# A change to a kernel

A Trainium2 kernel in raw Bass. Each change is traced through the code before it is run; then its result is given, and at the end why.

## The inputs

From the reference program:

~~~python
kernel_name = 'mk_decoder_postln_d4_seqx_r8_1b4884'
~~~

The reference program's inputs, by name, type and shape:

~~~text
x: float32 [128, 64, 128]
ctx_1024: float32 [128, 64, 128]
mask_BxS2_ik0: int32 [128, 64]
mask_Bx1xSxS2_bk0: bool [128, 1, 64, 64]
L0_attn_gate_w: float32 [128, 8]
L0_attn_gate_b: float32 [8]
L0_attn_w1: float32 [8, 128, 512]
L0_attn_b1: float32 [8, 512]
L0_attn_w2: float32 [8, 512, 128]
L0_attn_b2: float32 [8, 128]
L0_xattn_Wq: float32 [128, 128]
L0_xattn_bq: float32 [128]
L0_xattn_Wk: float32 [128, 128]
L0_xattn_bk: float32 [128]
L0_xattn_Wv: float32 [128, 128]
L0_xattn_bv: float32 [128]
L0_ffn_W1: float32 [512, 128]
L0_ffn_b1: float32 [512]
L0_ffn_W2: float32 [128, 512]
L0_ffn_b2: float32 [128]
L1_attn_Wq: float32 [128, 128]
L1_attn_Wk: float32 [128, 128]
L1_attn_Wv: float32 [128, 128]
L1_attn_Wo: float32 [128, 128]
L1_attn_lambda_q1: float32 [8]
L1_attn_lambda_k1: float32 [8]
L1_attn_lambda_q2: float32 [8]
L1_attn_lambda_k2: float32 [8]
L1_xattn_W_q: float32 [128, 128]
L1_xattn_W_k: float32 [128, 128]
L1_xattn_W_v: float32 [128, 128]
L1_xattn_b_v: float32 [128]
L1_xattn_W_o: float32 [128, 128]
L1_xattn_b_o: float32 [128]
L1_ffn_router_w: float32 [32, 128]
L1_ffn_router_b: float32 [32]
L1_ffn_weights1: float32 [32, 128, 32]
L1_ffn_bias1: float32 [32, 32]
L1_ffn_weights2: float32 [32, 32, 128]
L1_ffn_bias2: float32 [32, 128]
L2_attn_Wq: float32 [128, 128]
L2_attn_Wk: float32 [64, 128]
L2_attn_Wv: float32 [64, 128]
L2_attn_Wo: float32 [128, 128]
L2_attn_bo: float32 [128]
L2_xattn_q_w: float32 [128, 128]
L2_xattn_q_b: float32 [128]
L2_xattn_k_w: float32 [128, 128]
L2_xattn_k_b: float32 [128]
L2_xattn_v_w: float32 [128, 128]
L2_xattn_v_b: float32 [128]
L2_ffn_dw_kernel: float32 [128, 1, 3]
L2_ffn_dw_bias: float32 [128]
L2_ffn_pw_w: float32 [128, 128]
L2_ffn_pw_b: float32 [128]
L2_ffn_router_w: float32 [8, 128]
L2_ffn_router_b: float32 [8]
L2_ffn_expert_w: float32 [8, 128, 128]
L2_ffn_expert_b: float32 [8, 128]
L2_ffn_out_w: float32 [128, 128]
L2_ffn_out_b: float32 [128]
L2_ffn_norm_w: float32 [128]
L2_ffn_ff_down_w: float32 [32, 128]
L2_ffn_ff_down_b: float32 [32]
L2_ffn_ff_up_w: float32 [128, 32]
L2_ffn_ff_up_b: float32 [128]
L3_attn_W_qkva: float32 [384, 128]
L3_attn_gamma: float32 [128]
L3_xattn_Wq: float32 [128, 128]
L3_xattn_bq: float32 [128]
L3_xattn_Wk: float32 [128, 128]
L3_xattn_bk: float32 [128]
L3_xattn_Wv: float32 [128, 128]
L3_xattn_bv: float32 [128]
L3_xattn_Wo: float32 [128, 128]
L3_xattn_bo: float32 [128]
L3_ffn_wg: float32 [128, 8]
L3_ffn_W1: float32 [8, 128, 512]
L3_ffn_b1: float32 [8, 512]
L3_ffn_W2: float32 [8, 512, 128]
L3_ffn_b2: float32 [8, 128]
~~~

## The kernel

This version passes the check below. Parts that the changes do not touch are left out, as marked.

~~~python
import math
from contextlib import ExitStack
import numpy as np
import concourse.bass as bass
from concourse import mybir
N_SUBLAYERS = tuple(range(1, 13))
ALU = mybir.AluOpType
ACT = mybir.ActivationFunctionType
F32 = mybir.dt.float32
I32 = mybir.dt.int32
U8 = mybir.dt.uint8
U32 = mybir.dt.uint32
AX_X = mybir.AxisListType.X
B, S, D = 128, 64, 128
TOKENS = B * S
TILE = 128
TILES = TOKENS // TILE
CHUNK = 512
# ... lines 19 to 29 left out
class Step:
    def __init__(self, i, u, per):
        self.i, self.u, self.per = i, u, per
    def shift(self, k):
        q, u = divmod(self.u + k, self.per)
        return Step(self.i + q if q else self.i, u, self.per)
    @property
    def n(self):
        return self.i * self.per + self.u
    @property
    def exists(self):
        return not isinstance(self.i, int) or self.i >= 0
    def inside(self, count):
        return not isinstance(self.i, int) or 0 <= self.n < count
SCRATCH = {}
def hold(eng):
    reg = SCRATCH[eng.engine]
    if eng.engine == mybir.EngineType.SP:
        eng.reg_add(reg, reg, 1)
        eng.reg_alu(reg, reg, 1, ALU.min)
    else:
        eng.reg_alu(reg, reg, 1, ALU.bitwise_or)
def done(step, times=1, extra=0):
    return step.n * times + times + extra
def nth(step, per, m):
    return step.n * per + m
def landed(step, dmas=1):
    n = step.n // 2 if isinstance(step.i, int) else step.i * (step.per // 2) + step.u // 2
    return (n + 1) * (16 * dmas)
class StepCount:
    def __init__(self, step, per):
        self.step, self.per, self.k = step, per, 0
    def next(self):
# ... lines 63 to 75 stand in the diff
        def sb(name, shape, dt=F32):
            return ctx.enter_context(nc.sbuf_tensor(name, shape, dt))
        self.x_tok = sb("x_tok", [128, TILES, D])
        self.x_T = sb("x_T", [128, TOKENS])
        self.ident = sb("ident", [128, 128])
        self.ones = sb("ones", [128, 128])
        self.minus_half = sb("minus_half", [128, 8])
        self.headmask = sb("headmask", [128, 8])
# ... lines 84 to 93 left out
class Tail:
    def __init__(self, net, sb, sem, final):
        self.net, self.final = net, final
# ... lines 97 to 103 left out
        self.summed = sem("resid_summed")
# ... lines 105 to 109 left out
        self.xT_ready = sem("ln_out_transposed")
        self.xT_copied = sem("ln_out_T_copied")
# ... lines 112 to 123 left out
    def inverse_std(self, pool, t):
# ... lines 125 to 135 left out
    def normalise(self, dve, t):
        p = t.u % 2
        dve.wait_ge(self.rstd_done, done(t))
        if t.shift(-2).exists:
            dve.wait_ge(self.stored[t.shift(-2).u % 2], landed(t.shift(-2), self.stores))
        if not self.final:
            if t.shift(-2).exists:
                dve.wait_ge(self.xT_ready, done(t.shift(-2)))
        dve.tensor_scalar(self.xn[:, p, :], self.r[:, p, :], self.mv[:, p, 0:1], self.rstd[:, p, 0:1],
                          ALU.subtract, ALU.mult).then_inc(self.normed, 1)
    def transpose(self, pe, t, bank):
        if self.final:
            return
        pe.wait_ge(self.normed, done(t))
        if t.shift(-1).exists:
            pe.wait_ge(self.xT_copied, done(t.shift(-1)))
        pe.transpose(bank, self.xn[:, t.u % 2, :], self.net.ident[:, :]).then_inc(self.xT_ready, 1)
    def copy_transposed(self, act, t, bank):
        if self.final:
            return
        act.wait_ge(self.xT_ready, done(t))
        if t.shift(-2).exists:
            act.wait_ge(self.stored[t.shift(-2).u % 2], landed(t.shift(-2), self.stores))
        act.activation(self.xT[:, t.u % 2, :], bank, ACT.Copy).then_inc(self.xT_copied, 1)
    def store(self, sp, t):
# ... lines 161 to 173 left out
def attention(net, final, name, wq, wk, wv, dv=HD, bq=None, bk=None, bv=None, wo=None, bo=None,
# ... lines 175 to 177 left out
    with ExitStack() as ctx:
        def sb(what, shape, dt=F32):
            return ctx.enter_context(nc.sbuf_tensor(f"{name}_{what}", shape, dt))
        def sem(what):
            return net.semaphore(f"{name}_{what}")
        def bank(what):
            return ctx.enter_context(nc.psum_tensor(f"{name}_{what}", [128, 512], F32))
        wq_s, wk_s = sb("wq", [128, 128]), sb("wk", [128, 128])
        wv_s = sb("wv", [128, 2, 8 * dv])
        bq_s, bk_s, bv_s = sb("bq", [128, 1]), sb("bk", [128, 1]), sb("bv", [128, 1])
        wqs_s, wks_s = sb("wq_swapped", [128, 128]), sb("wk_swapped", [128, 128])
        wo_s = sb("wo", [128, 128])
# ... lines 190 to 213 left out
        if rope:
            for dst, src in ((wqs_s, wq), (wks_s, wk)):
                for r in range(2):
                    loads.append((dst[:, :].rearrange("p (n r) -> p n r", r=2)[:, :, r],
                                  src.rearrange("p (n r) -> p n r", r=2)[:, :, 1 - r]))
# ... lines 219 to 223 left out
            loads.append((bias_const[:, :], dram[mask[1]]))
        x_in = sb("x_in", [128, 2, D])
# ... lines 226 to 234 stand in the diff
        maxima = sb("maxima", [128, HEADS])
        probs_T = sb("probs_T", [128, 8, TILE])
        recip = sb("recip", [128, HEADS])
        o_heads = sb("o_heads", [128, HEADS, dv])
        o_T = sb("o_T", [128, TILE])
        if lambdas is not None:
            o_diff, o_sq = sb("o_diff", [128, 8, dv]), sb("o_sq", [128, 8, dv])
            o_norm = sb("o_norm", [128, 8, dv])
# ... lines 243 to 252 left out
        n_loads = 1 + cross + (2 if mask and mask[1] == "keys" else 0) + (1 if mask and mask[1] == "full" else 0)
        score_bank = [bank("scores0"), bank("scores1")]
        qk_bank = bank("qk_ps")
        v_bank = bank("v_ps")
# ... lines 257 to 259 left out
        oT_ps, y_ps, xT_ps = tail_bank[:, 0:128], tail_bank[:, 128:256], tail_bank[:, 256:384]
        tail = Tail(net, sb, sem, final)
        weights = sem("weights_loaded")
# ... lines 263 to 269 stand in the diff
        max_done = sem("max_done")
        shifted = [sem("scores0_shifted"), sem("scores1_shifted")]
# ... lines 272 to 276 left out
        O_STEPS = 1 if lambdas is None else 6
        o_ready = sem("output_ready")
        ms_ready, ms_eps_done, rms_done = sem("ms_ready"), sem("ms_eps_done"), sem("rms_done")
        oT_ready, oT_copied, y_ready = sem("oT_ready"), sem("oT_copied"), sem("y_ready")
        biased, mask_ready, mask_step = sem("residual_biased"), sem("mask_ready"), sem("mask_step")
# ... lines 282 to 287 stand in the diff
            @block.sync
            def _(sp):
                for dst, src in loads:
                    with nc.allow_non_contiguous_dma(reason="weights, once"):
                        sp.dma_start(dst, src).then_inc(weights, 16)
                def load_operands(t):
# ... lines 294 to 300 stand in the diff
                            sp.wait_ge(mask_ready, done(before))
                            hold(sp)
                    sp.dma_start(xT_in[:, p, :], net.x_T[:, tile_cols(t)]).then_inc(loaded[p], 16)
                    if cross:
                        sp.dma_start(cT_in[:, p, :], dram["ctx_T"][:, tile_cols(t)]).then_inc(loaded[p], 16)
                    if mask and mask[1] == "keys":
                        for b in range(2):
                            sp.dma_start(mask_in[64 * b:64 * b + 64, p, :],
                                         dram["mask_keys"][bass.ds(t.n * 2 + b, 1), :].to_broadcast([64, S]))\
                                .then_inc(loaded[p], 16)
                    if mask and mask[1] == "full":
                        sp.dma_start(mask_in[:, p, :], dram["mask_full"][bass.ds(t.n * TILE, TILE), :])\
                            .then_inc(loaded[p], 16)
                def load_residual(t):
                    p = t.u % 2
                    if t.shift(-2).exists:
# ... lines 317 to 356 stand in the diff
                    for g in range(2):
                        if t.shift(-1).exists:
                            if mask is None:
                                pe.wait_ge(shifted[g], done(t.shift(-1)))
                            else:
                                pe.wait_ge(bounded_s, done(t.shift(-1), 2, g - 1))
# ... lines 363 to 370 stand in the diff
                    for g in range(2):
                        pe.wait_ge(exped[g], done(t))
                        if t.shift(-1).exists:
                            pe.wait_ge(turned_copied[g], done(t.shift(-1)))
                        for k in range(4):
                            h = 8 * g + 2 * k
                            last = pe.transpose(pT_bank[g][:, 128 * k:128 * k + 128],
                                                probs[:, t.u % 2, h:h + 2, :].rearrange("p h j -> p (h j)"),
                                                net.ident[:, :])
                        last.then_inc(turned[g], 1)
                def mix_values(t):
                    for g in range(2):
                        pe.wait_ge(turned_copied[g], done(t))
                    pe.wait_ge(v_copied, done(t, 2))
                    if lambdas is None:
                        if t.shift(-1).exists:
                            pe.wait_ge(o_ready, done(t.shift(-1)))
# ... lines 388 to 390 left out
                    for b in range(2):
                        for k in range(8):
                            last = pe.matmul(o_bank[64 * b:64 * b + 64, W2 * k:W2 * k + W2],
# ... lines 394 to 433 stand in the diff
                act.wait_ge(consts, 1)
                if lambdas is not None:
# ... lines 436 to 459 stand in the diff
                        if t.shift(-1).exists:
                            act.wait_ge(mixed, done(t.shift(-1)))
                        act.activation(probs_T[:, 4 * g:4 * g + 4, :].rearrange("p k t -> p (k t)"), pT_bank[g][:, :],
                                       ACT.Copy).then_inc(turned_copied[g], 1)
                def exponentials(t):
                    for g in range(2):
                        act.wait_ge(shifted[g], done(t))
# ... lines 467 to 497 stand in the diff
                if lambdas is not None:
                    dve.tensor_tensor(lam_prod[:, :, :], lam_in[:, 0::2, :], lam_in[:, 1::2, :], ALU.mult)\
# ... lines 500 to 509 left out
                def rope_products(t):
                    dve.wait_ge(projected, done(t))
                    if t.shift(-1).exists:
                        dve.wait_ge(qk_copied, done(t.shift(-1)))
                    dve.tensor_tensor(qk_parts[:, :, :].rearrange("p a t -> p (a t)"), qk_bank[:, :],
                                      table[:, :, :, :].rearrange("p a b s -> p (a b s)"), ALU.mult)\
                        .then_inc(rope_mult, 1)
                def shift_scores(t):
# ... lines 518 to 520 left out
                    for g in range(2):
                        heads = slice(8 * g, 8 * g + 8)
                        dve.wait_ge(scored[g], done(t))
                        src = score_bank[g][:, :].rearrange("p (h j) -> p h j", h=8)
                        if mask is not None:
# ... lines 526 to 530 left out
                            dve.tensor_tensor(bounded[:, heads, :], src, m, ALU.add if mask[0] == "add" else ALU.min)\
                                .then_inc(bounded_s, 1)
                            dve.wait_ge(bounded_s, done(t, 2, g - 1))
                            src = bounded[:, heads, :]
# ... lines 535 to 541 left out
                def heads_output(t):
# ... lines 543 to 549 left out
                    if lambdas is None:
                        if t.shift(-1).exists:
                            dve.wait_ge(oT_ready if wo is not None else tail.summed, done(t.shift(-1)))
                        dve.tensor_tensor(o_heads[:, :, :], o_ps[:, :, 0:dv], per_head.to_broadcast([128, HEADS, dv]),
                                          ALU.mult).then_inc(o_ready, 1)
                        return
                    odd = recip[:, :].rearrange("p (k r) -> p k r", r=2)[:, :, 1]
                    dve.tensor_scalar(odd, odd, neg_lam[:, 1:2], None, ALU.mult).then_inc(o_steps, 1)
                    dve.wait_ge(o_steps, steps.next())
                    hold(dve)
                    dve.tensor_tensor(o_heads[:, :, :], o_ps[:, :, 0:dv], per_head.to_broadcast([128, HEADS, dv]),
                                      ALU.mult).then_inc(o_steps, 1)
# ... lines 562 to 567 left out
                    dve.tensor_tensor(o_sq[:, :, :], o_diff[:, :, :], o_diff[:, :, :], ALU.mult).then_inc(o_steps, 1)
# ... lines 569 to 576 left out
                    if t.shift(-1).exists:
                        dve.wait_ge(oT_ready, done(t.shift(-1)))
                    dve.tensor_tensor(o_norm[:, :, :], o_diff[:, :, :],
                                      rms_inv[:, :].rearrange("p (k o) -> p k o", o=1).to_broadcast([128, 8, dv]),
                                      ALU.mult).then_inc(o_ready, 1)
                def residual(t):
                    p = t.u % 2
                    if wo is not None:
                        dve.wait_ge(y_ready, done(t))
                    if row is not None:
                        dve.wait_ge(biased, done(t))
# ... lines 588 to 619 stand in the diff
                flat = v_blocks[:, :, :, :, :].rearrange("p a b k w -> p (a b k) w")
                pool.memset(flat, 0.0).then_inc(mask_step, 1)
                pool.wait_ge(mask_step, 1)
                pool.memset(flat[0:64, :, dv:dv + 1], 1.0).then_inc(mask_step, 1)
                pool.wait_ge(mask_step, 2)
                pool.memset(flat[64:128, :, 2 * dv + 1:2 * dv + 2], 1.0).then_inc(consts, 1)
# ... lines 626 to 647 stand in the diff
                        pool.wait_ge(loaded[t.u % 2], landed(t, n_loads))
                        hold(pool)
# ... lines 650 to 652 left out
                        if mask[1] == "keys":
                            pool.tensor_scalar(mask_one[:, p, :], mask_in[:, p, :], 0.0, -3.3e38, ALU.is_gt, ALU.mult)\
# ... lines 655 to 662 left out
                def bias_residual(t):
                    p = t.u % 2
                    if row is not None:
                        pool.wait_ge(x_loaded[t.u % 2], landed(t))
                        hold(pool)
                        if t.shift(-2).exists:
                            pool.wait_ge(tail.summed, done(t.shift(-2)))
                            hold(pool)
                        pool.tensor_tensor(x_res[:, p, :], x_in[:, p, :], add_row[:, :], ALU.add).then_inc(biased, 1)
                def rms(t):
# ... lines 673 to 677 left out
                    pool.tensor_scalar(ms_eps[:, :], ms[:, :], 1.0 / (dv * keep), 1e-5 / keep, ALU.mult, ALU.add)\
                        .then_inc(ms_eps_done, 1)
                    pool.wait_ge(ms_eps_done, done(t))
                    hold(pool)
                    if t.shift(-1).exists:
# ... lines 683 to 710 stand in the diff
        self.weights = self.sem("weights_loaded")
        self.loads = []
    def sb(self, what, shape, dt=F32):
        return self.ctx.enter_context(self.nc.sbuf_tensor(f"{self.name}_{what}", shape, dt))
    def sem(self, what):
        return self.net.semaphore(f"{self.name}_{what}")
    def bank(self, what):
        return self.ctx.enter_context(self.nc.psum_tensor(f"{self.name}_{what}", [128, 512], F32))
    def load(self, what, shape, src, view=None):
# ... lines 720 to 724 left out
    def start_loads(self, eng):
        for dst, src in self.loads:
            with self.nc.allow_non_contiguous_dma(reason="weights, once"):
                eng.dma_start(dst, src).then_inc(self.weights, 16)
    def await_weights(self, eng):
        eng.wait_ge(self.weights, 16 * len(self.loads))
class ChunkInput:
    def __init__(self, sub, cross=False):
        self.sub, self.net = sub, sub.net
        self.x = sub.sb("x_in", [128, 2, PER, D])
        self.xT = sub.sb("xT_in", [128, 2, CHUNK])
        self.cT = sub.sb("cT_in", [128, 2, CHUNK]) if cross else None
        self.loaded = [sub.sem("chunk_loaded_even"), sub.sem("chunk_loaded_odd")]
        self.dmas = 3 if cross else 2
    def load(self, sp, c, used):
# ... lines 740 to 744 left out
        sp.dma_start(self.x[:, p, :, :], self.net.x_tok[:, bass.ds(c.n * PER, PER), :]).then_inc(self.loaded[p], 16)
# ... lines 746 to 750 left out
class ChunkTail:
    def __init__(self, sub, final, summed=None):
        self.net, self.final = sub.net, final
        sb, sem = sub.sb, sub.sem
# ... lines 755 to 761 left out
        self.summed, self.sums = summed if summed else (sem("resid_summed"), 1)
# ... lines 763 to 767 left out
        self.xT_ready = sem("ln_out_transposed")
        self.xT_copied = sem("ln_out_T_copied")
# ... lines 770 to 782 left out
    def inverse_std(self, pool, c):
        p = c.u % 2
        pool.wait_ge(self.moments_done, done(c))
        hold(pool)
        pool.tensor_scalar(self.ve[:, :], self.mv[:, p, :, 1], LN_EPS, None, ALU.add).then_inc(self.ve_done, 1)
        pool.wait_ge(self.ve_done, done(c))
        hold(pool)
        pool.tensor_tensor(self.rstd[:, p, :], self.ve[:, :], self.net.minus_half[:, 0:PER], ALU.pow)\
            .then_inc(self.rstd_done, 1)
    def normalise(self, dve, c):
# ... lines 793 to 803 left out
    def transpose(self, pe, c, bank):
        if self.final:
            return
        pe.wait_ge(self.normed, done(c))
        if c.shift(-1).exists:
            pe.wait_ge(self.xT_copied, done(c.shift(-1)))
        for k in range(PER):
            last = pe.transpose(bank[:, TILE * k:TILE * k + TILE], self.xn[:, c.u % 2, k, :], self.net.ident[:, :])
        last.then_inc(self.xT_ready, 1)
    def copy_transposed(self, act, c, bank):
        if self.final:
            return
        act.wait_ge(self.xT_ready, done(c))
        if c.shift(-2).exists:
            act.wait_ge(self.stored[c.shift(-2).u % 2], landed(c.shift(-2), self.stores))
        act.activation(self.xT[:, c.u % 2, :], bank[:, :], ACT.Copy).then_inc(self.xT_copied, 1)
    def store(self, sp, c):
# ... lines 821 to 838 left out
def chunk_loop(eng, body):
    def turn(i):
        for u in range(2):
            body(Step(i, u, 2))
# ... lines 843 to 849 left out
        def body(c):
            if c.shift(-1).inside(CHUNKS):
                tail.store(sp, c.shift(-1))
            if c.shift(2).inside(CHUNKS):
                inp.load(sp, c.shift(2), used)
# ... lines 855 to 864 left out
        sb, self.steps = sub.sb, sub.sem("router_steps")
# ... lines 866 to 875 left out
    def rank(self, dve, steps, got, bias=None):
# ... lines 877 to 927 left out
def moe(net, final, name, gate_w, w1, b1, w2, b2, gelu, gate_b=None, top=1):
    nc, dram = net.nc, net.dram
    E = EXPERTS
    with ExitStack() as ctx:
        sub = Sublayer(net, ctx, name)
        sb, sem, bank = sub.sb, sub.sem, sub.bank
# ... lines 934 to 940 left out
        if top == 1:
            before = sub.load("before", [128, 128], dram["c_before"])
# ... lines 943 to 964 left out
        tail = ChunkTail(sub, final, (out_added, E))
        SHIFTED, RUN, MIXED = (5, 11, 17) if top == 1 else (5, None, 12)
        R = MIXED
        with nc.Block() as block:
            stream(sub, block, inp, tail, [(started, 1), (hid_ready, E * FB)])
            @block.tensor
            def _(pe):
# ... lines 972 to 981 left out
                def output(c, e):
# ... lines 983 to 1069 left out
            def _(dve):
# ... lines 1071 to 1074 left out
                def route(c):
# ... lines 1076 to 1078 left out
                    got = route_bank[:, 0:PER * E].rearrange("p (k e) -> p k e", k=PER)
# ... lines 1080 to 1147 left out
def ternary_ffn(net, final, name):
    nc, dram = net.nc, net.dram
    with ExitStack() as ctx:
        sub = Sublayer(net, ctx, name)
        sb, sem, bank = sub.sb, sub.sem, sub.bank
# ... lines 1153 to 1161 left out
        inp, tail = ChunkInput(sub), ChunkTail(sub, final)
# ... lines 1163 to 1167 left out
        hid_ready, hid_done, y_ready, biased = sem("hid_ready"), sem("hid_done"), sem("y_ready"), sem("biased")
# ... lines 1169 to 1202 left out
                def body(c):
                    for b in range(FB):
                        act.wait_ge(hid_ready, nth(c, FB, b + 1))
                        if c.shift(-2).exists:
                            act.wait_ge(y_ready, done(c.shift(-2)))
                        act.activation(hid[:, c.u % 2, b, :], hid_bank[b][:, :], ACT.Gelu, bias=b1_s[:, b:b + 1])\
                            .then_inc(hid_done, 1)
                    if c.shift(-2).inside(CHUNKS):
                        tail.copy_transposed(act, c.shift(-2), xT_bank)
# ... lines 1212 to 1252 left out
                def body(c):
                    p = c.u % 2
                    dve.wait_ge(y_ready, done(c))
                    dve.wait_ge(biased, done(c))
                    if c.shift(-2).exists:
                        dve.wait_ge(tail.normed, done(c.shift(-2)))
                    dve.tensor_tensor(tail.r[:, p, :, :], per_tile(y_bank[p][:, :]), x_res[:, p, :, :], ALU.add)\
                        .then_inc(tail.summed, 1)
                    tail.moments(dve, c)
                    tail.normalise(dve, c)
# ... lines 1263 to 1277 left out
def moe_small(net, final, name):
    nc, dram = net.nc, net.dram
    E, KB = 32, 8
    with ExitStack() as ctx:
        sub = Sublayer(net, ctx, name)
        sb, sem, bank = sub.sb, sub.sem, sub.bank
# ... lines 1284 to 1298 left out
        inp, tail = ChunkInput(sub), ChunkTail(sub, final)
# ... lines 1300 to 1303 left out
        hid_ready, hid_done, y_ready = sem("hid_ready"), sem("hid_done"), sem("y_ready")
        R = 7
        with nc.Block() as block:
# ... lines 1307 to 1360 left out
                def body(c):
                    for b in range(KB):
                        act.wait_ge(hid_ready, nth(c, KB, b + 1))
                        if c.shift(-1).exists:
                            act.wait_ge(y_ready, done(c.shift(-1)))
                        act.activation(hid[:, b, :], hid_bank[b % 3][:, :], ACT.Relu, bias=b1_s[:, b:b + 1])\
                            .then_inc(hid_done, 1)
                    if c.shift(-1).inside(CHUNKS):
                        tail.copy_transposed(act, c.shift(-1), xT_bank)
# ... lines 1370 to 1372 left out
            def _(dve):
# ... lines 1374 to 1410 left out
                def residual(c):
# ... lines 1412 to 1420 left out
                def body(c):
                    if c.shift(-1).inside(CHUNKS):
                        tail.normalise(dve, c.shift(-1))
                    if c.shift(1).inside(CHUNKS):
                        route(c.shift(1))
                    residual(c)
# ... lines 1427 to 1432 left out
def gated_scan(net, final, name):
    nc, dram = net.nc, net.dram
    with ExitStack() as ctx:
        sub = Sublayer(net, ctx, name)
        sb, sem, bank = sub.sb, sub.sem, sub.bank
# ... lines 1438 to 1443 left out
        inp, tail = ChunkInput(sub), ChunkTail(sub, final)
# ... lines 1445 to 1447 left out
        xs_T, xs_copied, projected = sem("xsT_ready"), sem("xsT_copied"), sem("projected")
        gated, s_steps, y_ready = sem("gate_ready"), sem("scan_steps"), sem("y_ready")
# ... lines 1450 to 1545 left out
                def body(c):
                    pool.wait_ge(n_steps, nth(c, 4, 3))
                    hold(pool)
                    if c.shift(-1).exists:
                        pool.wait_ge(n_steps, nth(c.shift(-1), 4, 4))
                        hold(pool)
                    pool.tensor_tensor(inv[:, :], ss_max[:, :], net.minus_half[:, 0:PER], ALU.pow).then_inc(inverted, 1)
                    tail.inverse_std(pool, c)
                chunk_loop(pool, body)
def conv_moe(net, final, name):
# ... lines 1556 to 1561 left out
    with ExitStack() as ctx:
        sub = Sublayer(net, ctx, name)
        sb, sem, bank = sub.sb, sub.sem, sub.bank
# ... lines 1565 to 1590 left out
        inp, tail = ChunkInput(sub), ChunkTail(sub, final)
# ... lines 1592 to 1605 left out
        with nc.Block() as block:
# ... lines 1607 to 1708 left out
            def _(dve):
# ... lines 1710 to 1782 left out
                first = first_chunks()[0]
# ... lines 1784 to 1817 left out
def single_head(net, final, name):
# ... lines 1819 to 1822 left out
    with ExitStack() as ctx:
        sub = Sublayer(net, ctx, name)
        sb, sem, bank = sub.sb, sub.sem, sub.bank
        w_s = [sub.load(k, [128, D], op(k)) for k in ("Wq", "Wk", "Wv")]
        b_s = [sub.load(k, [128, 1], op(k).rearrange("(p o) -> p o", o=1)) for k in ("bq", "bk")]
        bv = sub.row("bv", op("bv"), D)
        qk = [sb("q_T", [128, CHUNK]), sb("k_T", [128, CHUNK])]
# ... lines 1830 to 1835 left out
        inp, tail = ChunkInput(sub, cross=True), ChunkTail(sub, final)
        qk_bank, v_bank, score_bank = [bank("q_ps"), bank("k_ps")], bank("v_ps"), bank("scores")
        pT_bank, o_bank, xT_bank = bank("pT"), bank("o_ps"), bank("xT")
        cleared, projected, copied = sem("cleared"), sem("projected"), sem("projections_copied")
        scored, shift_steps, exped = sem("scores_ready"), sem("shift_steps"), sem("probs_ready")
        turned, turned_copied, mixed = sem("probs_transposed"), sem("probs_T_copied"), sem("values_mixed")
        sum_steps, biased = sem("sum_steps"), sem("biased")
        with nc.Block() as block:
            stream(sub, block, inp, tail, [(biased, 1), (projected, 1)])
            @block.tensor
            def _(pe):
                sub.await_weights(pe)
                def scores(c):
# ... lines 1849 to 1890 left out
            def _(act):
                sub.await_weights(act)
                act.wait_ge(cleared, 1)
                def copy_projected(c):
# ... lines 1895 to 2013 left out
def build_program(nc, dram):
    with ExitStack() as ctx:
        net = Net(nc, ctx, dram)
        loaded, set_up = nc.alloc_semaphore("stream_loaded"), nc.alloc_semaphore("set_up")
        for eng in (nc.tensor, nc.vector, nc.gpsimd, nc.sync):
# ... lines 2019 to 2035 left out
        def halves(m, dv=HD):
# ... lines 2037 to 2081 left out
        for eng in (nc.tensor, nc.vector, nc.gpsimd, nc.sync):
# ... lines 2083 to 2087 left out
def kernel(**inputs):
# ... lines 2089 to 2116 left out
    dram = {k: nc.dram_tensor(f"in_{k}", a.shape, mybir.dt.from_np(a.dtype), kind="ExternalInput").ap()
            for k, a in arrays.items()}
    dram["out"] = nc.dram_tensor("out_dram", (TOKENS, D), F32, kind="ExternalOutput").ap()
# ... lines 2120 to 2122 left out
~~~

## The check

Each version is built for the chip and then run in the instruction-level simulator with its race detector on. The run must end, and the outputs must be finite and agree with the reference within bounds. A version can fail by a data race, a semaphore race, a deadlock, NaN or inf, wrong values, a read of memory that it has not written, or a refusal by the build. The simulator fills memory that was never written with NaN and refuses most reads of bytes that still belong to an earlier tile. The race detector takes semaphore waits and drains, with what follows from them, as order. Queue order serves between TensorE's matmuls and transposes, except in the row-tile case below; on another engine it does not order a compute instruction's write after an earlier compute instruction's read, whatever the distance. It also counts as data races, when nothing orders them, two engines on one PSUM bank and 32-partition quadrant, reads included; two matmuls from different row tiles of one tiling mode into one bank and quadrant; and two Pool instructions in which different Q7 cores both read or both write the same 16 partitions, the cores being counted from each operand's start partition. A wait on an engine's compute instruction covers its earlier compute instructions. Most reads of SBUF or PSUM bytes last written under another tensor's name are refused, padding included.

## Change 1, to the kernel above

~~~diff
--- before.py
+++ after.py
@@ -63,13 +63,14 @@
         self.k += 1
         assert self.k <= self.per
         return nth(self.step, self.per, self.k)
-def run_loop(eng, per, count, body):
+def run_loop(eng, per, count, body, first=2, last=1):
     turns = count // per
-    body(0)
-    body(1)
-    with eng.Fori(2, turns - 1) as i:
+    for i in range(first):
         body(i)
-    body(turns - 1)
+    with eng.Fori(first, turns - last) as i:
+        body(i)
+    for i in range(turns - last, turns):
+        body(i)
 class Net:
     def __init__(self, nc, ctx, dram):
         self.nc, self.dram = nc, dram
@@ -226,9 +227,9 @@
         xT_in = sb("xT_in", [128, 2, TILE])
         cT_in = sb("cT_in", [128, 2, TILE]) if cross else xT_in
         x_res = sb("x_res", [128, 2, D]) if row is not None else x_in
-        qk = sb("qk", [128, 2, TILE])
+        qk = sb("qk", [128, 2, 2, TILE])
         qk_parts = sb("qk_parts", [128, 4, TILE]) if rope else None
-        k_blocks = sb("k_blocks", [128, 8, TILE])
+        k_blocks = sb("k_blocks", [128, 2, 8, TILE])
         v_blocks = sb("v_blocks", [128, 2, 2, 8, W2])
         probs = sb("probs", [128, 2, HEADS, S])
         bounded = sb("bounded", [128, HEADS, S]) if mask else None
@@ -263,7 +264,8 @@
         consts = sem("consts_ready")
         loaded = [sem("operands_loaded_even"), sem("operands_loaded_odd")]
         x_loaded = [sem("residual_loaded_even"), sem("residual_loaded_odd")]
-        projected, qk_copied, v_copied = sem("projected"), sem("qk_copied"), sem("v_copied")
+        projected, v_projected = sem("qk_projected"), sem("v_projected")
+        qk_copied, v_copied = sem("qk_copied"), sem("v_copied")
         spread = sem("keys_spread")
         scored = [sem("scores0_ready"), sem("scores1_ready")]
         bounded_s = sem("scores_bounded")
@@ -282,6 +284,14 @@
         rope_mult = sem("rope_multiplied")
         lam_steps = sem("lambda_steps")
         PERB = 2
+        SUM = 0 if wo is None else 2
+        NORM = SUM + 1
+        end = Step(TILES // 2, 0, PERB)
+        def tile_loop(eng, turn):
+            def body(i):
+                for u in range(PERB):
+                    turn(Step(i, u, PERB))
+            run_loop(eng, PERB, TILES, body, first=3, last=2)
         o_out = o_heads[:, :, :].rearrange("p h d -> p (h d)") if lambdas is None else \
             o_norm[:, :, :].rearrange("p h d -> p (h d)")
         with nc.Block() as block:
@@ -294,7 +304,7 @@
                     p = t.u % 2
                     before = t.shift(-2)
                     if before.exists:
-                        sp.wait_ge(projected, done(before))
+                        sp.wait_ge(v_projected, done(before))
                         hold(sp)
                     if mask_tile is not None:
                         if before.exists:
@@ -317,40 +327,43 @@
                         sp.wait_ge(biased if row is not None else tail.summed, done(t.shift(-2)))
                         hold(sp)
                     sp.dma_start(x_in[:, p:p + 1, :], net.x_tok[:, bass.ds(t.n, 1), :]).then_inc(x_loaded[p], 16)
-                def body(i):
-                    for u in range(PERB):
-                        t = Step(i, u, PERB)
-                        if t.shift(2).inside(TILES):
-                            load_operands(t.shift(2))
-                        if t.shift(-2).inside(TILES):
-                            tail.store(sp, t.shift(-2))
-                        if t.shift(1).inside(TILES):
-                            load_residual(t.shift(1))
-                load_operands(Step(0, 0, PERB))
-                load_operands(Step(0, 1, PERB))
-                load_residual(Step(0, 0, PERB))
-                run_loop(sp, PERB, TILES, body)
-                for k in (2, 1):
-                    tail.store(sp, Step(TILES // 2, 0, PERB).shift(-k))
+                def turn(t):
+                    if t.shift(3).inside(TILES):
+                        load_operands(t.shift(3))
+                    if t.shift(2 - SUM).inside(TILES):
+                        load_residual(t.shift(2 - SUM))
+                    if t.shift(-NORM).inside(TILES):
+                        tail.store(sp, t.shift(-NORM))
+                for n in range(3):
+                    load_operands(end.shift(n - TILES))
+                    if n < 2 - SUM:
+                        load_residual(end.shift(n - TILES))
+                tile_loop(sp, turn)
+                for k in range(NORM):
+                    tail.store(sp, end.shift(k - NORM))
                 tail.all_stored(sp)
             @block.tensor
             def _(pe):
                 pe.wait_ge(weights, 16 * len(loads))
                 def project(t):
                     p = t.u % 2
-                    pe.wait_ge(loaded[t.u % 2], landed(t, n_loads))
+                    pe.wait_ge(loaded[p], landed(t, n_loads))
                     if t.shift(-1).exists:
                         pe.wait_ge(qk_copied if not rope else rope_mult, done(t.shift(-1)))
+                    products = [(wq_s, xT_in), (wk_s, cT_in)] + ([(wqs_s, xT_in), (wks_s, xT_in)] if rope else [])
+                    for k, (w, src) in enumerate(products):
+                        last = pe.matmul(qk_bank[:, 128 * k:128 * k + 128], w[:, :], src[:, p, :],
+                                         start=True, stop=True)
+                    last.then_inc(projected, 1)
+                def project_values(t):
+                    p = t.u % 2
                     if t.shift(-1).exists:
                         pe.wait_ge(v_copied, done(t.shift(-1), 2))
-                    products = [(wq_s, xT_in), (wk_s, cT_in)] + ([(wqs_s, xT_in), (wks_s, xT_in)] if rope else [])
-                    for k, (w, src) in enumerate(products):
-                        pe.matmul(qk_bank[:, 128 * k:128 * k + 128], w[:, :], src[:, p, :], start=True, stop=True)
                     for b in range(2):
                         for r in range(2):
                             last = pe.matmul(v_bank[64 * r:64 * r + 64, 128 * b:128 * b + 8 * dv],
                                              cT_in[:, p, 64 * b:64 * b + 64], wv_s[:, r, :], start=True, stop=True)
-                    last.then_inc(projected, 1)
+                    last.then_inc(v_projected, 1)
                 def scores(t):
                     pe.wait_ge(spread, done(t))
                     pe.wait_ge(qk_copied, done(t))
@@ -363,8 +376,8 @@
                         hold(pe)
                         for b in range(2):
                             last = pe.matmul(score_bank[g][64 * b:64 * b + 64, :],
-                                             qk[64 * g:64 * g + 64, 0, 64 * b:64 * b + 64],
-                                             k_blocks[64 * g:64 * g + 64, :, 64 * b:64 * b + 64],
+                                             qk[64 * g:64 * g + 64, t.u % 2, 0, 64 * b:64 * b + 64],
+                                             k_blocks[64 * g:64 * g + 64, t.u % 2, :, 64 * b:64 * b + 64],
                                              start=True, stop=True)
                         last.then_inc(scored[g], 1)
                 def transpose_probs(t):
@@ -394,40 +407,43 @@
                                              probs_T[:, k, 64 * b:64 * b + 64], v_blocks[:, t.u % 2, b, k, :],
                                              start=True, stop=True)
                     last.then_inc(mixed, 1)
+                def turn_output(t):
+                    if wo is not None:
+                        if t.shift(-2).inside(TILES):
+                            pe.wait_ge(tail.summed, done(t.shift(-2)))
+                        if t.shift(-1).inside(TILES):
+                            if not final and t.shift(-NORM - 1).exists:
+                                pe.wait_ge(tail.xT_copied, done(t.shift(-NORM - 1)))
+                            pe.wait_ge(o_ready, done(t.shift(-1)))
+                            pe.transpose(oT_ps, o_out, net.ident[:, :]).then_inc(oT_ready, 1)
+                    if t.shift(-NORM).inside(TILES):
+                        tail.transpose(pe, t.shift(-NORM), xT_ps)
                 def output(t):
-                    if wo is None:
+                    if wo is None or not t.shift(-1).inside(TILES):
                         return
-                    pe.wait_ge(o_ready, done(t))
-                    if t.shift(-1).exists:
-                        pe.wait_ge(tail.summed, done(t.shift(-1)))
-                    tail_copied = t.shift(-2)
-                    if not final:
-                        if tail_copied.exists:
-                            pe.wait_ge(tail.xT_copied, done(tail_copied))
-                    pe.transpose(oT_ps, o_out, net.ident[:, :]).then_inc(oT_ready, 1)
-                    pe.wait_ge(oT_copied, done(t))
+                    if not final and t.shift(-NORM).exists:
+                        pe.wait_ge(tail.xT_copied, done(t.shift(-NORM)))
+                    pe.wait_ge(oT_copied, done(t.shift(-1)))
                     pe.matmul(y_ps, o_T[:, :], wo_s[:, :], start=True, stop=True).then_inc(y_ready, 1)
-                def body(i):
-                    for u in range(PERB):
-                        t = Step(i, u, PERB)
-                        if t.shift(1).inside(TILES):
-                            project(t.shift(1))
-                            scores(t.shift(1))
-                        transpose_probs(t)
-                        mix_values(t)
-                        if t.shift(-2).inside(TILES):
-                            if wo is not None:
-                                if t.shift(-1).exists:
-                                    pe.wait_ge(tail.summed, done(t.shift(-1)))
-                            tail.transpose(pe, t.shift(-2), xT_ps)
-                        output(t)
-                project(Step(0, 0, PERB))
-                scores(Step(0, 0, PERB))
-                run_loop(pe, PERB, TILES, body)
-                last = Step(TILES // 2, 0, PERB)
-                pe.wait_ge(tail.summed, TILES)
-                for k in (2, 1):
-                    tail.transpose(pe, last.shift(-k), xT_ps)
+                def turn(t):
+                    if t.shift(1).inside(TILES):
+                        project_values(t.shift(1))
+                    if t.shift(2).inside(TILES):
+                        project(t.shift(2))
+                    if t.shift(1).inside(TILES):
+                        scores(t.shift(1))
+                    transpose_probs(t)
+                    turn_output(t)
+                    mix_values(t)
+                    output(t)
+                project(end.shift(-TILES))
+                project_values(end.shift(-TILES))
+                project(end.shift(1 - TILES))
+                scores(end.shift(-TILES))
+                tile_loop(pe, turn)
+                for k in range(NORM):
+                    turn_output(end.shift(k))
+                    output(end.shift(k))
             @block.scalar
             def _(act):
                 act.wait_ge(weights, 16 * len(loads))
@@ -436,24 +452,27 @@
                     act.wait_ge(lam_steps, 2)
                     act.activation(lam_exp[:, :], lam_sum[:, :], ACT.Exp).then_inc(lam_steps, 1)
                 def copy_projected(t):
+                    p = t.u % 2
+                    if rope:
+                        return
                     act.wait_ge(projected, done(t))
-                    if not rope:
-                        for g in range(2):
-                            if t.shift(-1).exists:
-                                act.wait_ge(scored[g], done(t.shift(-1)))
-                        if bq is not None:
-                            act.activation(qk[:, 0, :], qk_bank[:, 0:128], ACT.Identity, bias=bq_s[:, 0:1])
-                            act.activation(qk[:, 1, :], qk_bank[:, 128:256], ACT.Identity, bias=bk_s[:, 0:1])\
-                                .then_inc(qk_copied, 1)
-                        else:
-                            act.activation(qk[:, :, :].rearrange("p a t -> p (a t)"), qk_bank[:, 0:256], ACT.Copy)\
-                                .then_inc(qk_copied, 1)
+                    if t.shift(-2).exists:
+                        act.wait_ge(scored[1], done(t.shift(-2)))
+                    if bq is not None:
+                        act.activation(qk[:, p, 0, :], qk_bank[:, 0:128], ACT.Identity, bias=bq_s[:, 0:1])
+                        act.activation(qk[:, p, 1, :], qk_bank[:, 128:256], ACT.Identity, bias=bk_s[:, 0:1])\
+                            .then_inc(qk_copied, 1)
+                    else:
+                        act.activation(qk[:, p, :, :].rearrange("p a t -> p (a t)"), qk_bank[:, 0:256], ACT.Copy)\
+                            .then_inc(qk_copied, 1)
+                def copy_values(t):
+                    act.wait_ge(v_projected, done(t))
                     if t.shift(-2).exists:
                         act.wait_ge(mixed, done(t.shift(-2)))
                     for r in range(2):
+                        got = v_bank[64 * r:64 * r + 64, 0:256].rearrange("p (b x) -> p b x", b=2)[:, :, 0:8 * dv]
                         act.activation(v_blocks[64 * r:64 * r + 64, t.u % 2, :, :, r * (dv + 1):r * (dv + 1) + dv],
-                                       v_bank[64 * r:64 * r + 64, 0:256].rearrange("p (b x) -> p b x", b=2)[:, :, 0:8 * dv]
-                                       .rearrange("p b (k d) -> p b k d", k=8), ACT.Copy).then_inc(v_copied, 1)
+                                       got.rearrange("p b (k d) -> p b k d", k=8), ACT.Copy).then_inc(v_copied, 1)
                 def copy_turned(t):
                     for g in range(2):
                         act.wait_ge(turned[g], done(t))
@@ -467,31 +486,34 @@
                         e = probs[:, t.u % 2, 8 * g:8 * g + 8, :].rearrange("p h j -> p (h j)")
                         act.activation(e, e, ACT.Exp, scale=scale).then_inc(exped[g], 1)
                 def copy_output(t):
-                    if wo is None:
-                        return
-                    act.wait_ge(oT_ready, done(t))
-                    if t.shift(-1).exists:
-                        act.wait_ge(y_ready, done(t.shift(-1)))
-                    if bv is not None:
-                        act.activation(o_T[:, :], oT_ps, ACT.Identity, bias=bv_s[:, 0:1]).then_inc(oT_copied, 1)
-                    else:
-                        act.activation(o_T[:, :], oT_ps, ACT.Copy).then_inc(oT_copied, 1)
-                def body(i):
-                    for u in range(PERB):
-                        t = Step(i, u, PERB)
-                        if t.shift(1).inside(TILES):
-                            copy_projected(t.shift(1))
-                        copy_turned(t)
-                        if t.shift(1).inside(TILES):
-                            exponentials(t.shift(1))
-                        if t.shift(-2).inside(TILES):
-                            tail.copy_transposed(act, t.shift(-2), xT_ps)
-                        copy_output(t)
-                copy_projected(Step(0, 0, PERB))
-                exponentials(Step(0, 0, PERB))
-                run_loop(act, PERB, TILES, body)
-                for k in (2, 1):
-                    tail.copy_transposed(act, Step(TILES // 2, 0, PERB).shift(-k), xT_ps)
+                    if wo is not None and t.shift(-1).inside(TILES):
+                        act.wait_ge(oT_ready, done(t.shift(-1)))
+                        if not final and t.shift(-NORM).exists:
+                            act.wait_ge(tail.xT_ready, done(t.shift(-NORM)))
+                        if t.shift(-2).exists:
+                            act.wait_ge(y_ready, done(t.shift(-2)))
+                        if bv is not None:
+                            act.activation(o_T[:, :], oT_ps, ACT.Identity, bias=bv_s[:, 0:1]).then_inc(oT_copied, 1)
+                        else:
+                            act.activation(o_T[:, :], oT_ps, ACT.Copy).then_inc(oT_copied, 1)
+                    if t.shift(-NORM).inside(TILES):
+                        tail.copy_transposed(act, t.shift(-NORM), xT_ps)
+                def turn(t):
+                    if t.shift(1).inside(TILES):
+                        copy_values(t.shift(1))
+                    if t.shift(2).inside(TILES):
+                        copy_projected(t.shift(2))
+                    copy_turned(t)
+                    copy_output(t)
+                    if t.shift(1).inside(TILES):
+                        exponentials(t.shift(1))
+                copy_projected(end.shift(-TILES))
+                copy_values(end.shift(-TILES))
+                copy_projected(end.shift(1 - TILES))
+                exponentials(end.shift(-TILES))
+                tile_loop(act, turn)
+                for k in range(NORM):
+                    copy_output(end.shift(k))
             @block.vector
             def _(dve):
                 dve.wait_ge(weights, 16 * len(loads))
@@ -588,32 +610,29 @@
                     else:
                         dve.wait_ge(x_loaded[t.u % 2], landed(t))
                     tail.sum_and_moments(dve, t, y_ps if wo is not None else o_out, x_res[:, p, :])
-                def body(i):
-                    for u in range(PERB):
-                        t = Step(i, u, PERB)
-                        if t.shift(1).inside(TILES):
-                            if rope:
-                                rope_products(t.shift(1))
-                            shift_scores(t.shift(1))
-                        if t.shift(-2).inside(TILES):
-                            tail.normalise(dve, t.shift(-2))
-                        if wo is None:
-                            heads_output(t)
-                            dve.wait_ge(o_ready, done(t))
-                            residual(t)
-                        else:
-                            if t.shift(-1).inside(TILES):
-                                residual(t.shift(-1))
-                            heads_output(t)
+                def add_and_normalise(t):
+                    if t.shift(-SUM).inside(TILES):
+                        residual(t.shift(-SUM))
+                    if t.shift(-NORM).inside(TILES):
+                        tail.normalise(dve, t.shift(-NORM))
+                def turn(t):
+                    if rope and t.shift(2).inside(TILES):
+                        rope_products(t.shift(2))
+                    if wo is not None:
+                        add_and_normalise(t)
+                    if t.shift(1).inside(TILES):
+                        shift_scores(t.shift(1))
+                    heads_output(t)
+                    if wo is None:
+                        dve.wait_ge(o_ready, done(t))
+                        add_and_normalise(t)
                 if rope:
-                    rope_products(Step(0, 0, PERB))
-                shift_scores(Step(0, 0, PERB))
-                run_loop(dve, PERB, TILES, body)
-                last = Step(TILES // 2, 0, PERB)
-                tail.normalise(dve, last.shift(-2))
-                if wo is not None:
-                    residual(last.shift(-1))
-                tail.normalise(dve, last.shift(-1))
+                    rope_products(end.shift(-TILES))
+                    rope_products(end.shift(1 - TILES))
+                shift_scores(end.shift(-TILES))
+                tile_loop(dve, turn)
+                for k in range(NORM):
+                    add_and_normalise(end.shift(k))
             @block.gpsimd
             def _(pool):
                 pool.wait_ge(weights, 16 * len(loads))
@@ -626,22 +645,21 @@
                 def add_rope(t):
                     pool.wait_ge(rope_mult, done(t))
                     hold(pool)
-                    for g in range(2):
-                        if t.shift(-1).exists:
-                            pool.wait_ge(scored[g], done(t.shift(-1)))
-                            hold(pool)
-                    pool.tensor_tensor(qk[:, :, :], qk_parts[:, 0:2, :], qk_parts[:, 2:4, :], ALU.add)\
+                    if t.shift(-2).exists:
+                        pool.wait_ge(scored[1], done(t.shift(-2)))
+                        hold(pool)
+                    pool.tensor_tensor(qk[:, t.u % 2, :, :], qk_parts[:, 0:2, :], qk_parts[:, 2:4, :], ALU.add)\
                         .then_inc(qk_copied, 1)
                 def spread_keys(t):
+                    p = t.u % 2
                     pool.wait_ge(qk_copied, done(t))
                     hold(pool)
-                    for g in range(2):
-                        if t.shift(-1).exists:
-                            pool.wait_ge(scored[g], done(t.shift(-1)))
-                            hold(pool)
-                    pool.tensor_tensor(k_blocks[:, :, :], qk[:, 1:2, :].to_broadcast([128, 8, TILE]),
-                                       net.headmask[:, :].rearrange("p (h o) -> p h o", o=1).to_broadcast([128, 8, TILE]),
-                                       ALU.mult).then_inc(spread, 1)
+                    if t.shift(-2).exists:
+                        pool.wait_ge(scored[1], done(t.shift(-2)))
+                        hold(pool)
+                    lanes = net.headmask[:, :].rearrange("p (h o) -> p h o", o=1)
+                    pool.tensor_tensor(k_blocks[:, p, :, :], qk[:, p, 1:2, :].to_broadcast([128, 8, TILE]),
+                                       lanes.to_broadcast([128, 8, TILE]), ALU.mult).then_inc(spread, 1)
                 def prepare(t):
                     p = t.u % 2
                     if mask_tile is not None:
@@ -683,28 +701,33 @@
                         pool.wait_ge(o_ready, done(t.shift(-1)))
                         hold(pool)
                     pool.tensor_tensor(rms_inv[:, :], ms_eps[:, :], net.minus_half[:, :], ALU.pow).then_inc(rms_done, 1)
-                def body(i):
-                    for u in range(PERB):
-                        t = Step(i, u, PERB)
-                        if t.shift(1).inside(TILES):
-                            if rope:
-                                add_rope(t.shift(1))
-                            spread_keys(t.shift(1))
-                            prepare(t.shift(1))
+                def turn(t):
+                    if t.shift(-SUM).inside(TILES) and wo is not None:
+                        tail.inverse_std(pool, t.shift(-SUM))
+                    if t.shift(1 - SUM).inside(TILES):
+                        bias_residual(t.shift(1 - SUM))
+                    if t.shift(2).inside(TILES):
+                        if rope:
+                            add_rope(t.shift(2))
+                        spread_keys(t.shift(2))
+                        prepare(t.shift(2))
+                    rms(t)
+                    if wo is None:
+                        tail.inverse_std(pool, t)
+                for n in range(2):
+                    t = end.shift(n - TILES)
+                    if rope:
+                        add_rope(t)
+                    spread_keys(t)
+                    prepare(t)
+                    if n < 1 - SUM:
                         bias_residual(t)
-                        if wo is None:
-                            tail.inverse_std(pool, t)
-                        else:
-                            if t.shift(-1).inside(TILES):
-                                tail.inverse_std(pool, t.shift(-1))
-                            rms(t)
-                if rope:
-                    add_rope(Step(0, 0, PERB))
-                spread_keys(Step(0, 0, PERB))
-                prepare(Step(0, 0, PERB))
-                run_loop(pool, PERB, TILES, body)
+                tile_loop(pool, turn)
                 if wo is not None:
-                    tail.inverse_std(pool, Step(TILES // 2, 0, PERB).shift(-1))
+                    for k in range(SUM):
+                        if k < SUM - 1:
+                            bias_residual(end.shift(k + 1 - SUM))
+                        tail.inverse_std(pool, end.shift(k - SUM))
 class Sublayer:
     def __init__(self, net, ctx, name):
         self.net, self.nc, self.ctx, self.name = net, net.nc, ctx, name
~~~

### Trace

1. The diff, hunk by hunk.
 - `run_loop` gains `first=2, last=1`.
 - `qk` and `k_blocks` get two slots (+1 KiB and +4 KiB per partition).
 - `projected` is split into `projected` and `v_projected`.
 - `SUM`, `NORM`, `end` and `tile_loop` (first=3, last=2) are new.
 - SP: operands are loaded three tiles ahead, `load_residual` moves to t+2-SUM, the store to t-NORM.
 - PE: `project_values` is separate, scores use slot `t.u % 2`, `turn_output` stands before `mix_values`, `output` after it.
 - ACT: `copy_values` is separate and `copy_output` covers the tail copies.
 - DVE: `add_and_normalise` stands before the scores with `wo`, after the heads without it.
 - Pool: rope, spread and prepare run two tiles ahead; the `bias_residual` and `inverse_std` offsets change.

2. Loop bounds. With the defaults, `run_loop` issues bodies 0 and 1, `Fori(2, turns - 1)`, then turns-1, exactly as before, so other callers are unchanged. For attention TILES = 64 and turns = 32: bodies 0..2 cover tiles 0..5, the loop covers i = 3..29 (tiles 6..59), and bodies 30 and 31 cover 60..63. Symbolic steps always report `inside`; the furthest ahead is 59+3 = 62 and the furthest back 6-4 = 2. Both exist.

3. Can an operand slot be overwritten early? `load_operands(t+3)` waits `v_projected` of t+1. On PE, `project(t+1)` is issued a turn before `project_values(t+1)`, so that wait covers both readers. The prologue's third load waits `v_projected >= 1`, which PE's prologue supplies from tile 0. `project_values` has no `loaded` wait of its own, but PE already met it in `project` of the same tile.

4. qk and k_blocks slots. The writer of tile t waits `scored[1]` of t-2. PE issues g=0 before g=1, and a wait covers earlier instructions, so both groups are covered. `spread_keys(t-2)`, which reads qk, precedes `scores(t-2)` through `spread`. That closes the write-after-read on Pool too. Every printed reader indexes the slot.

5. Projection banks. `project(t+2)` waits `qk_copied` or `rope_mult` of t+1 before writing `qk_bank`; `project_values(t+1)` waits `v_copied` at 2(t+1), both halves of tile t. The only readers are those ACT or DVE instructions, so neither bank is shared at one time.

6. The tail bank with `wo` (SUM = 2, NORM = 3). The PSUM page of the Trainium skill makes any two engines on one bank and quadrant a collision, so oT, y and xT must alternate. PE turn t waits `summed` of t-2 and `xT_copied` of t-4, writes oT of t-1 and xT of t-3. ACT waits `oT_ready` of t-1 and `xT_ready` of t-3 before reading either. PE waits `xT_copied` of t-3 and `oT_copied` of t-1 before y of t-1. DVE reads y after `y_ready`. The epilogue at 64 handles oT 63 and xT 61, at 65 it waits `summed >= 64` before xT 62, at 66 it turns 63. Exclusion holds.

7. Progress with `wo`. At turn t DVE's residual(t-2) needs y of t-2, from PE's turn t-1, and normalise(t-3) needs `rstd_done` of t-3, from Pool's turn t-1. PE's `tail.transpose` of t-3 in turn t needs normalise(t-3), which DVE issues before `shift_scores(t+1)` and `heads_output(t)`. No wait there points to work behind PE's `mix_values(t)`. Pool's residual bias ends with tile 63 in the epilogue. This path runs.

8. Progress without `wo`: SUM = 0, NORM = 1. Here the order differs. DVE's `turn` has
 `heads_output(t)` / `if wo is None:` / `dve.wait_ge(o_ready, done(t))` / `add_and_normalise(t)`.
 So normalise(t-1) is issued after `heads_output(t)`. PE's `turn` has `transpose_probs(t)`, `turn_output(t)`, `mix_values(t)`, and `turn_output` ends in
 `if t.shift(-NORM).inside(TILES): tail.transpose(pe, t.shift(-NORM), xT_ps)`,
 which for a sublayer that is not final starts with `pe.wait_ge(self.normed, done(t))`. Does PE then wait on something that needs its own later `mix_values`?

9. Running that by hand.
 - Turn 0: t-1 = -1 is not inside, so PE skips the transpose and mixes tile 0, giving `mixed` = 1. DVE computes the heads and residual of tile 0; normalise(-1) is skipped. `normed` = 0.
 - Turn 1, PE: values of 2, project 3, scores 2, probabilities of 1 turned, then `tail.transpose` of tile 0, waiting `normed >= 1`.
 - Turn 1, DVE: `shift_scores(2)` passes, since PE has issued scores 2. `heads_output(1)` reads `o_ps` of tile 1, produced only by PE's `mix_values(1)`, queued behind the blocked transpose. Its exact wait line is left out (543 to 549), yet the operand `o_ps[:, :, 0:dv]` demands tile 1's product.
 - DVE also waits `o_ready` at 2 before `add_and_normalise(1)`, the only place where normalise(0) is issued. `normed` stays 0.
 The wait cycle is PE transpose(0) → DVE normalise(0) → DVE heads_output(1) → PE mix_values(1) → PE transpose(0). The queues issue in order, and no other engine increments `normed`.

10. Did the old order avoid it? Before, PE transposed t-2 after `mix_values(t)`, and DVE normalised t-2 before `heads_output(t)`. Both orders have been reversed for this branch.

11. Is the branch reached? `wo=None` is the default, and the branches for it stand throughout the function. The call sites in `build_program` are left out. A `final` sublayer would return from `transpose` at once and escape, but only the last of twelve is final, so a call without `wo` is most likely not final.

12. The remaining places. Without `wo`, `bias_residual(t+1)` waits `summed` of t-1 and `load_residual(t+2)` waits the bias or sum of t; both are reachable before the block. SBUF growth is 5 KiB per partition and the total cannot be formed from printed lines. One extra semaphore per attention sublayer is small.

13. Weighing: buffers and banks look ordered, and the `wo` path progresses. The one fault is the cycle in step 9, which occurs on every schedule at turn 1 of a non-final attention without an output projection. No earlier race was found, so the forecast is that the run stops with PE waiting for `normed` and DVE for `mixed`.

Verdict before the run: it deadlocks (chance of passing: 7 in 100).

### Result

The version deadlocked.

~~~text
DeadlockException: Deadlock detected!
simulate(): machine quiescent with 11 timeline(s) still parked — deadlock:
  Core 0: PE waits for DVE, DVE waits for PE.
  The program has branches, so an instruction said to be still to come may never run.
  Core 0: PE is stuck at I-15671 (Matmult, kernel.py:153): L2_xattn_ln_normed (Sem107) is 0 and must be >= 1. DVE I-16606 (TensorScalarPtr, kernel.py:145) would add 1, but comes 8 instructions after I-16592, where DVE is stuck; 11 more instructions would add to it.
  Core 0: DVE is stuck at I-16592 (Reciprocal, kernel.py:568): L2_xattn_values_mixed (Sem135) is 1 and must be >= 2. PE I-15691 (Matmult, kernel.py:406) would add 1, but comes 18 instructions after I-15671, where PE is stuck; 10 more instructions would add to it.
  Core 0: ACT is stuck at I-16302 (Activation, kernel.py:160): L2_xattn_ln_out_transposed (Sem108) is 0 and must be >= 1. PE I-15671 (Matmult, kernel.py:153) would add 1, but PE is stuc
~~~

## Trying a fix

Step 9 found this. In `L2_xattn`, PE's transpose waits `ln_normed` >= 1 (it is 0), 18 instructions ahead of `mix_values`. DVE's Reciprocal waits `values_mixed` >= 2 (it is 1), 8 ahead of `normalise`. The ACT entry is cut. Only PE's order without `wo` needs mending.

~~~diff
--- before.py
+++ after.py
@@ -434,6 +434,9 @@
                         scores(t.shift(1))
                     transpose_probs(t)
-                    turn_output(t)
+                    if wo is not None:
+                        turn_output(t)
                     mix_values(t)
+                    if wo is None:
+                        turn_output(t)
                     output(t)
                 project(end.shift(-TILES))
~~~

Without `wo`, `mix_values(t)` now precedes the wait for `normed` of t-1, so DVE can finish `heads_output(t)` and reach `normalise` of t-1. ACT's copy of t-1 then follows, and SP's store; none needs a later PE turn. No count or space changes, and the build already passed. The `wo` order is unchanged. What remains is a race or a second stall in later sublayers that the deadlock hid, possibly in left-out lines. Chance of passing: 84 in 100.

The patched version passed the check.

The run confirms that putting `mix_values(t)` first in the branch without `wo` cures the deadlock; the patched version was not run on a chip. It gives up turning tile t-1 before tile t is mixed. "18 instructions ahead of `mix_values`" is inexact: the 18 run to the matmul that adds to `mixed`. "Only PE's order" overstates: DVE could issue `normalise` of t-1 before `heads_output(t)`, which was not run.

## Why change 1 failed

The rule comes from the code and the message: a wait must not need work queued behind itself. A chip would hang too. The hang-debugging page of the Trainium skill names unsatisfiable semaphore waits as a cause, and MATMULs keep program order. The old kernel was protected on both engines: it mixed tile t before transposing t-2, and normalised t-2 before `heads_output(t)`.

The trace in hindsight. Steps 8 and 9 decided it, and the message and the passing patched version bear them out.

Step 12 is false in part: "both are reachable before the block". With `row` None, `load_residual(3)` in turn 1 waits `tail.summed` at 2, and the residual of tile 1 stands behind the blocked `heads_output(1)`. Of the two waits in `load_residual`, the one on `biased` is reachable there. This does not alter the finding.

Step 2 is false in "the furthest back 6-4 = 2". With `wo`, normalise of t-3 itself waits on `stored` of t-5, so the loop reaches back to at least 6-5 = 1. That tile exists too, so the conclusion stands.

Step 9 rested on a left-out wait in `heads_output`, and step 11 on left-out call sites. The result settles both: DVE stops for the product of tile 1, and `L2_xattn` reaches the transpose, so it is not final. The trace named no second fault, and the patched version showed none.

To carry over. When a software pipeline's stages are reordered on one or more in-order engines, hand-run the first turns of every option branch, and check for each wait that its producer is not queued behind work needing an instruction that follows the wait.
